# A change to a kernel

A Trainium2 kernel in raw Bass. Each change is traced through the code before it is run; then its result is given, and at the end why.

## The inputs

From the reference program:

~~~python
kernel_name = 'mk_dlrm_tower_d1_rec_r8_e8b203'
~~~

The reference program's inputs, by name, type and shape:

~~~text
dense_ctx: float32 [512, 16]
ids: int32 [512, 48]
tbl_0: float32 [1250, 32]
tbl_1: float32 [125000, 32]
tbl_2: float32 [125000, 32]
tbl_3: float32 [1000, 32]
tbl_4: float32 [125000, 32]
tbl_5: float32 [1000, 32]
tbl_6: float32 [12500, 32]
tbl_7: float32 [1000, 32]
tbl_8: float32 [1250, 32]
tbl_9: float32 [12500, 32]
tbl_10: float32 [1250, 32]
tbl_11: float32 [125000, 32]
tbl_12: float32 [1250, 32]
tbl_13: float32 [1000, 32]
tbl_14: float32 [12500, 32]
tbl_15: float32 [1000, 32]
tbl_16: float32 [1250, 32]
tbl_17: float32 [1000, 32]
tbl_18: float32 [1250, 32]
tbl_19: float32 [1250, 32]
tbl_20: float32 [1250, 32]
tbl_21: float32 [1000, 32]
tbl_22: float32 [12500, 32]
tbl_23: float32 [125000, 32]
tbl_24: float32 [1000, 32]
tbl_25: float32 [12500, 32]
tbl_26: float32 [1000, 32]
tbl_27: float32 [125000, 32]
tbl_28: float32 [1000, 32]
tbl_29: float32 [1000, 32]
tbl_30: float32 [1250, 32]
tbl_31: float32 [12500, 32]
tbl_32: float32 [12500, 32]
tbl_33: float32 [12500, 32]
tbl_34: float32 [1250, 32]
tbl_35: float32 [12500, 32]
tbl_36: float32 [12500, 32]
tbl_37: float32 [1000, 32]
tbl_38: float32 [1250, 32]
tbl_39: float32 [12500, 32]
tbl_40: float32 [1250, 32]
tbl_41: float32 [1250, 32]
tbl_42: float32 [1250, 32]
tbl_43: float32 [1000, 32]
tbl_44: float32 [1250, 32]
tbl_45: float32 [12500, 32]
tbl_46: float32 [12500, 32]
tbl_47: float32 [1250, 32]
W_top1: float32 [208, 512]
b_top1: float32 [512]
W_top2: float32 [512, 256]
b_top2: float32 [256]
W_top3: float32 [256, 1]
L0_rec_W0: float32 [2304, 128]
L0_rec_b0: float32 [128]
L0_rec_W1: float32 [3072, 128]
L0_rec_b1: float32 [128]
~~~

## The kernel

This version passes the check below.

~~~python
import numpy as np
from contextlib import ExitStack
import concourse.bass as bass
from concourse import mybir
F32 = mybir.dt.float32
F32R = mybir.dt.float32r
I32 = mybir.dt.int32
ALU = mybir.AluOpType
ACT = mybir.ActivationFunctionType
AX = mybir.AxisListType
B, F, K, C = 512, 48, 32, 128
HID = C // 2
DENSE = 16
N1, N2 = 512, 256
P = 128
NBLK = B // P
KT = 4
COLS = KT * P
TILES = B * K // COLS
U, V = 8, 16
NA = F // U
NBX, NBY = F // V, HID // V
MIX = NA
SHIFTS = U // 2 + 1
RIGHT = [("x", 1), ("x", 2), ("x", 0), ("x", "mix"), ("y", 0), ("y", 1), ("y", 2), ("y", 3)]
NG, NGX, NGY = len(RIGHT), NBX + 1, NBY
BANKS = 4
assert NGX % BANKS == 0 and NGY % BANKS == 0
PAIRS0 = [((0, 0), (0, 1)), ((0, 1), (2, 3)), ((1, 1), (0, 1)), ((1, 1), (2, 4)), ((2, 3), (0, MIX))]
PAIRS1 = [((NGX + b, NGX + b), (2 * i, 2 * i + 1)) for b in range(NBY) for i in range(NA // 2)]
PAIRS = PAIRS0 + PAIRS1
NP0, NP1, NP = len(PAIRS0), len(PAIRS1), len(PAIRS)
FIRST = [min(j for j in range(NP) if g in PAIRS[j][0]) for g in range(NG)]
LAST = [max(j for j in range(NP) if g in PAIRS[j][0]) for g in range(NG)]
KIND = "PDPNPDPNPDPNPDPNP"
assert len(KIND) == NP
SPLIT = [j for j in range(NP) if KIND[j] != "N"]
NATIVE = [j for j in range(NP) if KIND[j] == "N"]
RING = 6
SLOT = [j % RING for j in range(NP0)] + [j % RING for j in range(NP1)]
assert NP0 <= RING and NP1 % RING == 0
GATHERS_PER_STEP = 7
LOOP_FROM = 5
assert LOOP_FROM % 2 == 1 and TILES % 2 == 0
PE_TRANSPOSE = 3
PE_LEFT = {MIX: 9, 0: 10, 1: 11, 2: 13, 3: 13, 4: 15, 5: 15}
PE_RIGHT = [13, 14, 16, 16, 1, 4, 7, 10]
ACT_ROWS = 0
ACT_HIGH_X = 6
ACT_LEFT = {MIX: 10, 0: 14, 1: 14, 2: 16, 3: 16, 4: NP, 5: NP}
ACT_RELU0 = 8
ACT_RELU1 = 3
DVE_LOW_Y = 9
DVE_LOW_X = 7
DVE_SUM1 = 5
DVE_SUM0 = 1
DVE_LATE = 1
LEFT_ORDER = [MIX, 0, 1, 2, 3, 4, 5]
PICK_RIGHT = {0: NA + 1, 1: NA + 2, 2: NA + 3, 3: NA + 4, "mix": NA + 5}
NPICK = NA + 6
def pair_index(s, j):
    if isinstance(s, int):
        if s == 0:
            return j
        if s == TILES:
            return NP * s - NP1 + j - NP0
    return s * NP + (j - NP1)
def count(kinds, s, j):
    n0 = sum(1 for x in range(NP0) if KIND[x] in kinds)
    n1 = sum(1 for x in range(NP0, NP) if KIND[x] in kinds)
    here = sum(1 for x in range(j + 1) if KIND[x] in kinds)
    if isinstance(s, int):
        if s == 0:
            return here
        if s == TILES:
            here -= n0
    return s * (n0 + n1) + (here - n1)
def group_index(s, g):
    if isinstance(s, int):
        if s == 0:
            return g
        if s == TILES:
            return NG * s - NGY + g - NGX
    return s * NG + (g - NGY)
def before(s, j, here):
    at = s if isinstance(s, int) else LOOP_FROM
    x, y = at, j
    while x >= 0:
        y -= 1
        if y < 0:
            x, y = x - 1, NP - 1
        if x >= 0 and present(x, y) and here(y):
            return pair_index(s, j) - (pair_index(at, j) - pair_index(x, y) - 1)
    return None
def present(s, j):
    if isinstance(s, int):
        return 0 <= s <= TILES and not (s == 0 and j >= NP0) and not (s == TILES and j < NP0)
    return True
def steps(engine, step):
    for s in range(-1, LOOP_FROM):
        step(s, s // 2, s % 2)
    with engine.Fori(0, (TILES - 1 - LOOP_FROM) // 2) as i:
        step(i * 2 + LOOP_FROM, i + LOOP_FROM // 2, 1)
        step(i * 2 + LOOP_FROM + 1, i + LOOP_FROM // 2 + 1, 0)
    for s in (TILES - 1, TILES):
        step(s, s // 2, s % 2)
def has(s, lo, hi):
    return not isinstance(s, int) or lo <= s <= hi
def build(nc, ids, dense, tables, w0, b0, w1, b1, wt1, bt1, wt2, bt2, wt3, pick_c, mix_rows_c, factors_c, out):
    with ExitStack() as ctx:
        def sb(name, shape, dt):
            return ctx.enter_context(nc.sbuf_tensor(name, shape, dt))
        def pb(name, shape, dt):
            return ctx.enter_context(nc.psum_tensor(name, shape, dt))
        def sem(name):
            return ctx.enter_context(nc.semaphore(name))
        mix_rows = sb("mix_rows", [P, 2], I32)
        factors = sb("factors", [P, 2], F32)
        idx = sb("idx", [P, NBLK, F], I32)
        rows = sb("rows", [P, F, NBLK * K], F32)
        rows_t = sb("rows_t", [P, KT, P], F32)
        ident = sb("ident", [P, P], F32)
        pick = sb("pick", [P, NPICK, P], F32R)
        xs = sb("xs", [P, COLS], F32R)
        left = sb("left", [P, 2 * NA + 1, COLS], F32)
        y = sb("y", [P, 2, COLS], F32)
        ys = sb("ys", [P, 2, COLS], F32R)
        z = sb("z", [P, 2, COLS], F32)
        prod = sb("prod", [P, RING, 2, COLS], F32)
        prod_hi = sb("prod_hi", [P, RING, 2, COLS], F32R)
        prod_lo = sb("prod_lo", [P, RING, 2, COLS], F32R)
        w_full = sb("w_full", [P, max(1, len(NATIVE)), 2, C], F32)
        w_hi = sb("w_hi", [P, len(SPLIT), 2, C], F32R)
        w_lo = sb("w_lo", [P, len(SPLIT), 2, C], F32R)
        sums0 = sb("sums0", [P, TILES // 2, P], F32)
        sums1 = sb("sums1", [P, TILES // 2, P], F32)
        bias0 = sb("bias0", [P, 1], F32)
        bias1 = sb("bias1", [P, 1], F32)
        top1 = sb("top1", [P, 2, N1], F32)
        top2 = sb("top2", [P, N1 // P, N2], F32)
        top3 = sb("top3", [P, N2 // P], F32)
        tbias1 = sb("tbias1", [P, N1 // P], F32)
        tbias2 = sb("tbias2", [P, N2 // P], F32)
        dense_in = sb("dense_in", [P, NBLK, DENSE], F32)
        h_in = sb("h_in", [P, 2, B], F32)
        h1 = left[:, 0:N1 // P, :]
        h2 = left[:, NA:NA + N2 // P, :]
        y_out = z[0:1, 0, :]
        pick_f = sums1[:, 0:NPICK, :]
        w0_fg = prod[:, 0:3].rearrange("p r e c -> p (r e c)")[:, 0:NA * NBX * C] \
            .rearrange("p (a b c) -> p a b c", a=NA, b=NBX)
        w0_gf = prod[:, 3:6].rearrange("p r e c -> p (r e c)")[:, 0:NA * NBX * C] \
            .rearrange("p (a b c) -> p a b c", a=NA, b=NBX)
        w1_fh = left[:, 0:NA].rearrange("p a c -> p (a c)").rearrange("p (a b c) -> p a b c", a=NA, b=NBY)
        w0_mix = left[:, NA, 0:2 * C].rearrange("p (o c) -> p o c", o=2)
        def weight(j):
            found = []
            for g, a in zip(*PAIRS[j]):
                of, b = RIGHT[g]
                found.append(w0_mix[:, 0, :] if a == MIX else (w0_fg if of == "x" else w1_fh)[:, a, b, :])
            return found
        acc0 = pb("acc0", [P, COLS], F32)
        acc1 = pb("acc1", [P, COLS], F32)
        right = pb("right", [P, BANKS, COLS], F32)
        stage = pb("stage", [P, 2, COLS], F32)
        ids_in = sem("ids_in")
        gathered = [sem(f"gathered{m}") for m in range(NBLK)]
        w_in = sem("w_in")
        mix_in = sem("mix_in")
        mix_w_in = sem("mix_w_in")
        factors_in = sem("factors_in")
        pick_in = sem("pick_in")
        small_in = sem("small_in")
        dense_inn = sem("dense_inn")
        consts = sem("consts")
        picks = sem("picks")
        pad0 = sem("pad0")
        w_sum = sem("w_sum")
        w_his = sem("w_his")
        w_los = sem("w_los")
        dense_t = sem("dense_t")
        dense_c = sem("dense_c")
        zeroed = sem("zeroed")
        tile_in = sem("tile_in")
        rows_t_ready = sem("rows_t_ready")
        transposed = sem("transposed")
        x_hi = sem("x_hi")
        x_lo = sem("x_lo")
        left_made = sem("left_made")
        left_ready = sem("left_ready")
        right_ready = sem("right_ready")
        multiplied = sem("multiplied")
        hi_ready = sem("hi_ready")
        lo_by_dve = sem("lo_by_dve")
        lo_by_pool = sem("lo_by_pool")
        contracted = sem("contracted")
        y_ready = sem("y_ready")
        y_hi = sem("y_hi")
        y_lo = sem("y_lo")
        z_ready = sem("z_ready")
        summed0 = sem("summed0")
        summed1 = sem("summed1")
        h_ready = sem("h_ready")
        top_mm = sem("top_mm")
        top_act = sem("top_act")
        stored = sem("stored")
        block = ctx.enter_context(nc.Block())
        W_DMAS = U * (2 * NBX + NBY)
        def load_weight(engine, dst, src, u, b):
            engine.dma_start(dst[V * u:V * (u + 1), :, b, :], src[u, b]).then_inc(w_in, 16)
        @block.sync
        def _(sp):
            sp.dma_start(idx[:], ids.rearrange("(m p) f -> p m f", p=P)).then_inc(ids_in, 16)
            sp.dma_start(mix_rows[:], mix_rows_c).then_inc(mix_in, 16)
            sp.dma_start(factors[:], factors_c).then_inc(factors_in, 16)
            sp.dma_start(pick_f, pick_c).then_inc(pick_in, 16)
            for u in range(U):
                for b in range(NBX):
                    load_weight(sp, w0_fg, w0.rearrange("(a u b v) c -> u b v a c", a=NA, u=U, b=NBX), u, b)
                    load_weight(sp, w0_gf, w0.rearrange("(b v a u) c -> u b v a c", b=NBX, v=V, a=NA), u, b)
            sp.dma_start(bias0[:], b0.rearrange("(p o) -> p o", o=1)).then_inc(small_in, 16)
            sp.dma_start(bias1[:], b1.rearrange("(p o) -> p o", o=1)).then_inc(small_in, 16)
            sp.dma_start(tbias1[:], bt1.rearrange("(p n) -> p n", p=P)).then_inc(small_in, 16)
            sp.dma_start(tbias2[:], bt2.rearrange("(p n) -> p n", p=P)).then_inc(small_in, 16)
            sp.dma_start(top3[:], wt3.rearrange("(p n) o -> p (n o)", p=P)).then_inc(small_in, 16)
            sp.dma_start(top2[:], wt2.rearrange("(p n) c -> p n c", p=P)).then_inc(small_in, 16)
            sp.dma_start(top1[:, 1, :], wt1[HID:HID + P, :]).then_inc(small_in, 16)
            sp.dma_start(dense_in[:], dense.rearrange("(m p) d -> p m d", p=P)).then_inc(dense_inn, 16)
            sp.wait_ge(zeroed, 1)
            sp.dma_start(top1[HID:P, 0, :], wt1[0:HID, :]).then_inc(small_in, 16)
            sp.dma_start(top1[0:DENSE, 0, :], wt1[HID + P:HID + P + DENSE, :]).then_inc(small_in, 16)
            sp.wait_ge(top_act, 3)
            sp.dma_start(out.rearrange("b o -> o b"), y_out).then_inc(stored, 16)
            sp.wait_ge(stored, 16)
        @block.gpsimd
        def _(pool):
            def gather(m, f):
                nc.gpsimd.indirect_dma_start(
                    rows[:, f, m * K:(m + 1) * K], None, tables[f],
                    bass.IndirectOffsetOnAxis(ap=idx[:, m, f:f + 1], axis=0)).then_inc(gathered[m], 16)
            pool.wait_ge(ids_in, 16)
            nc.gpsimd.memset(ident[:], 0.0).then_inc(consts, 1)
            pool.wait_ge(consts, 1)
            nc.gpsimd.affine_select(out=ident[:], in_=ident[:], compare_op=ALU.not_equal, fill=1.0, base=0,
                                    pattern=[[-1, P]], channel_multiplier=1).then_inc(consts, 1)
            pool.wait_ge(mix_in, 16)
            for f in range(F):
                gather(0, f)
                if f in (8, 9):
                    nc.gpsimd.indirect_dma_start(
                        w0_mix[:, f - 8, :], None, w0,
                        bass.IndirectOffsetOnAxis(ap=mix_rows[:, f - 8:f - 7], axis=0)).then_inc(mix_w_in, 16)
            def step(s, gathers=()):
                pairs = [j for j in range(NP) if KIND[j] == "P" and present(s, j)]
                gathers = list(gathers)
                for j in pairs:
                    for m, f in gathers[:1]:
                        gather(m, f)
                    gathers = gathers[1:]
                    pool.wait_ge(hi_ready, count("DP", s, j))
                    nc.gpsimd.tensor_tensor(prod_lo[:, SLOT[j]], prod[:, SLOT[j]],
                                            prod_hi[:, SLOT[j]].bitcast(F32), ALU.subtract) \
                        .then_inc(lo_by_pool, 1)
                for m, f in gathers:
                    gather(m, f)
            def admit():
                pool.sem_inc(tile_in, 1)
            pool.wait_ge(gathered[0], 16 * F)
            for t in range(P // (KT * NBLK)):
                admit()
            tiles_per_block = TILES // NBLK
            queue = [(m, f) for m in range(1, NBLK) for f in range(F)]
            last_gather_step = (NBLK - 1) * tiles_per_block
            for s in range(last_gather_step):
                m = s // tiles_per_block + 1
                mine = [q for q in queue if q[0] == m][:GATHERS_PER_STEP]
                queue = [q for q in queue if q not in mine]
                step(s, mine)
                if s % tiles_per_block == tiles_per_block - 2:
                    pool.wait_ge(gathered[m], 16 * F)
                    for t in range(tiles_per_block):
                        admit()
            assert not queue
            with pool.Fori(last_gather_step, TILES) as s:
                step(s)
            step(TILES)
        @block.tensor
        def _(pe):
            pe.wait_ge(consts, 2)
            pe.wait_ge(dense_inn, 16)
            for m in range(NBLK):
                last = nc.tensor.transpose(acc0[0:DENSE, m * P:(m + 1) * P], dense_in[:, m, :], ident[:])
            last.then_inc(dense_t, 1)
            pe.wait_ge(picks, 1)
            pe.wait_ge(w_his, 1)
            pe.wait_ge(w_los, 1)
            pe.wait_ge(dense_c, 1)
            def transpose(t):
                pe.wait_ge(rows_t_ready, t + 1)
                if has(t, 1, TILES):
                    pe.wait_ge(left_ready, t * (NA + 1) - 1)
                for k in range(KT):
                    last = nc.tensor.transpose(stage[:, 0, k * P:(k + 1) * P], rows_t[:, k, :], ident[:])
                last.then_inc(transposed, 1)
            def make_left(t, a):
                n = LEFT_ORDER.index(a)
                if n == 0:
                    pe.wait_ge(x_hi, t + 1)
                    pe.wait_ge(x_lo, t + 1)
                if n >= 2:
                    pe.wait_ge(left_ready, t * (NA + 1) + n - 1)
                elif n == 0 and has(t, 1, TILES):
                    pe.wait_ge(left_ready, t * (NA + 1))
                nc.tensor.matmul(stage[:, (1 + n) % 2, :], pick[:, a, :], xs[:], start=True, stop=True) \
                    .then_inc(left_made, 1)
            def make_right(s, par, g):
                done = before(s, FIRST[g], lambda j: any(x != g and (x - g) % BANKS == 0 for x in PAIRS[j][0]))
                if done is not None:
                    pe.wait_ge(multiplied, done)
                if g == NGX:
                    pe.wait_ge(y_hi, s)
                    pe.wait_ge(y_lo, s)
                src = xs[:] if g < NGX else ys[:, (par + 1) % 2, :]
                nc.tensor.matmul(right[:, g % BANKS, :], pick[:, PICK_RIGHT[RIGHT[g][1]], :], src,
                                 start=True, stop=True).then_inc(right_ready, 1)
            def contract(s, j):
                layer = int(j >= NP0)
                acc = (acc0, acc1)[layer][:]
                first, final = (j == 0, j == NP0 - 1) if layer == 0 else (j == NP0, j == NP - 1)
                if j == 0 and has(s, 1, TILES):
                    pe.wait_ge(y_ready, s)
                    pe.wait_ge(y_hi, s)
                if j == NP0 and has(s, 2, TILES):
                    pe.wait_ge(z_ready, s - 1)
                slot = SLOT[j]
                if KIND[j] == "N":
                    pe.wait_ge(multiplied, pair_index(s, j) + 1)
                    n = NATIVE.index(j)
                    for e in range(2):
                        last = nc.tensor.matmul(acc, w_full[:, n, e, :], prod[:, slot, e, :],
                                                start=(first and e == 0), stop=(final and e == 1))
                else:
                    n = SPLIT.index(j)
                    pe.wait_ge(hi_ready, count("DP", s, j))
                    for e in range(2):
                        nc.tensor.matmul(acc, w_hi[:, n, e, :], prod_hi[:, slot, e, :],
                                         start=(first and e == 0), stop=False)
                        nc.tensor.matmul(acc, w_lo[:, n, e, :], prod_hi[:, slot, e, :], start=False, stop=False)
                    if KIND[j] == "D":
                        pe.wait_ge(lo_by_dve, count("D", s, j))
                    else:
                        pe.wait_ge(lo_by_pool, count("P", s, j))
                    for e in range(2):
                        last = nc.tensor.matmul(acc, w_hi[:, n, e, :], prod_lo[:, slot, e, :],
                                                start=False, stop=(final and e == 1))
                last.then_inc(contracted, 1)
            def step(s, half, par):
                for j in range(NP):
                    for ahead in (0, 1):
                        t = s + ahead
                        if not has(t, 0, TILES - 1):
                            continue
                        here = j + NP * (1 - ahead)
                        if PE_TRANSPOSE == here:
                            transpose(t)
                        for a in LEFT_ORDER:
                            if PE_LEFT[a] == here:
                                make_left(t, a)
                        for g in range(NGX):
                            if PE_RIGHT[g] == here:
                                make_right(t, (par + ahead) % 2, g)
                    for g in range(NGX, NG):
                        if PE_RIGHT[g] == j and has(s, 1, TILES):
                            make_right(s, par, g)
                    if present(s, j):
                        contract(s, j)
            steps(pe, step)
            pe.wait_ge(small_in, 16 * 9)
            pe.wait_ge(h_ready, 3)
            banks = [acc0[:], acc1[:], stage[:, 0, :], stage[:, 1, :]]
            for n in range(N1 // P):
                for c in range(2):
                    last = nc.tensor.matmul(banks[n], top1[:, c, :].rearrange("p (m n) -> p n m", m=P)[:, n, :],
                                            h_in[:, c, :], start=(c == 0), stop=(c == 1))
            last.then_inc(top_mm, 1)
            pe.wait_ge(top_act, 1)
            for n in range(N2 // P):
                for c in range(N1 // P):
                    last = nc.tensor.matmul(right[:, n, :],
                                            top2[:, c, :].rearrange("p (m n) -> p n m", m=P)[:, n, :],
                                            h1[:, c, :], start=(c == 0), stop=(c == N1 // P - 1))
            last.then_inc(top_mm, 1)
            pe.wait_ge(top_act, 2)
            for c in range(N2 // P):
                last = nc.tensor.matmul(right[0:1, 2, :], top3[:, c:c + 1], h2[:, c, :],
                                        start=(c == 0), stop=(c == N2 // P - 1))
            last.then_inc(top_mm, 1)
        @block.vector
        def _(dve):
            nc.vector.memset(rows_t[:], 0.0).then_inc(pad0, 1)
            nc.vector.memset(top1[:, 0, :], 0.0)
            nc.vector.memset(h_in[:, 0, :], 0.0).then_inc(zeroed, 1)
            dve.wait_ge(pick_in, 16)
            nc.vector.tensor_copy(pick[:], pick_f).then_inc(picks, 1)
            dve.wait_ge(zeroed, 1)
            dve.wait_ge(dense_t, 1)
            nc.vector.tensor_copy(h_in[0:DENSE, 0, :], acc0[0:DENSE, :]).then_inc(dense_c, 1)
            dve.wait_ge(w_in, 16 * W_DMAS)
            for b in range(NBX):
                nc.vector.tensor_tensor(w0_fg[:, 0:2 * b + 1, b, :], w0_fg[:, 0:2 * b + 1, b, :],
                                        w0_gf[:, 0:2 * b + 1, b, :], ALU.add).then_inc(w_sum, 1)
            dve.wait_ge(mix_w_in, 32)
            nc.vector.tensor_tensor(w0_mix[:, 0, :], w0_mix[:, 0, :], w0_mix[:, 1, :], ALU.add).then_inc(w_sum, 1)
            dve.wait_ge(factors_in, 16)
            dve.wait_ge(w_sum, NBX + 1)
            for b in range(NBX):
                nc.vector.tensor_scalar(w0_fg[:, 2 * b, b, :], w0_fg[:, 2 * b, b, :], factors[:, 0:1], None,
                                        ALU.mult).then_inc(w_sum, 1)
            nc.vector.tensor_scalar(w0_mix[:, 0, :], w0_mix[:, 0, :], factors[:, 1:2], None, ALU.mult) \
                .then_inc(w_sum, 1)
            dve.wait_ge(w_his, 1)
            for n, j in enumerate(SPLIT):
                for e, w in enumerate(weight(j)):
                    last = nc.vector.tensor_tensor(w_lo[:, n, e, :], w, w_hi[:, n, e, :].bitcast(F32),
                                                   ALU.subtract)
            last.then_inc(w_los, 1)
            def low_x(t):
                dve.wait_ge(x_hi, t + 1)
                nc.vector.tensor_tensor(xs[HID:P, :], stage[0:HID, 0, :], xs[0:HID, :].bitcast(F32),
                                        ALU.subtract).then_inc(x_lo, 1)
            def low_y(s, par):
                dve.wait_ge(y_hi, s + 1)
                dve.wait_ge(y_ready, s + 1)
                nc.vector.tensor_tensor(ys[HID:P, par, :], y[0:HID, par, :], ys[0:HID, par, :].bitcast(F32),
                                        ALU.subtract).then_inc(y_lo, 1)
            def multiply(s, par, j):
                g, a = PAIRS[j]
                if j in FIRST:
                    dve.wait_ge(right_ready, group_index(s, max(g)) + 1)
                if j < NP0:
                    dve.wait_ge(left_ready, s * (NA + 1) + max(LEFT_ORDER.index(x) for x in a) + 1)
                free = before(s, j, lambda x: SLOT[x] == SLOT[j])
                if free is not None:
                    dve.wait_ge(contracted, free)
                t_par = par if j < NP0 else 1 - par
                at = [2 * NA if x == MIX else t_par * NA + x for x in a]
                x = g[0] % BANKS
                if g[0] == g[1]:
                    r = right[:, x, :].unsqueeze(1).broadcast_to([P, 2, COLS])
                else:
                    r = right[:, x:x + 2, :]
                nc.vector.tensor_tensor(prod[:, SLOT[j]], r, left[:, at[0]:at[1] + 1:at[1] - at[0], :],
                                        ALU.mult).then_inc(multiplied, 1)
            def low(s, j):
                dve.wait_ge(hi_ready, count("DP", s, j))
                nc.vector.tensor_tensor(prod_lo[:, SLOT[j]], prod[:, SLOT[j]],
                                        prod_hi[:, SLOT[j]].bitcast(F32), ALU.subtract).then_inc(lo_by_dve, 1)
            def sum_over_k(src, dst):
                return nc.vector.tensor_reduce(dst, src.rearrange("p t (k b) -> p b (t k)", k=KT), AX.X, ALU.add)
            def sum0(s, half):
                dve.wait_ge(y_ready, s)
                sum_over_k(y[HID:P], sums0[HID:P, bass.ds(half - 1, 1), :].rearrange("p o b -> p (o b)")) \
                    .then_inc(summed0, 1)
            def sum1(s, half):
                dve.wait_ge(z_ready, s - 1)
                sum_over_k(z[:], sums1[:, bass.ds(half - 1, 1), :].rearrange("p o b -> p (o b)")) \
                    .then_inc(summed1, 1)
            def step(s, half, par):
                late = []
                for j in range(NP):
                    if present(s, j):
                        multiply(s, par, j)
                    while late and (late[0] <= j - DVE_LATE or not present(s, j)):
                        low(s, late.pop(0))
                    if present(s, j) and KIND[j] == "D":
                        late.append(j)
                    if j == DVE_SUM0 and par == 0 and has(s, 2, TILES):
                        sum0(s, half)
                    if j == DVE_SUM1 and par == 1 and has(s, 3, TILES):
                        sum1(s, half)
                    if j == DVE_LOW_Y and has(s, 0, TILES - 1):
                        low_y(s, par)
                    if j == DVE_LOW_X and has(s, -1, TILES - 2):
                        low_x(s + 1)
                while late:
                    low(s, late.pop(0))
            steps(dve, step)
            per = TILES // 2 // NBLK
            dve.wait_ge(summed0, TILES // 2)
            dve.wait_ge(dense_c, 1)
            nc.vector.tensor_reduce(h_in[HID:P, 0, :].rearrange("p (m b) -> p m b", m=NBLK),
                                    sums0[HID:P].rearrange("p (m t) b -> p m b t", t=per),
                                    AX.X, ALU.add).then_inc(h_ready, 1)
            sum1(TILES + 1, TILES // 2)
            dve.wait_ge(summed1, TILES // 2)
            nc.vector.tensor_reduce(h_in[:, 1, :].rearrange("p (m b) -> p m b", m=NBLK),
                                    sums1[:].rearrange("p (m t) b -> p m b t", t=per),
                                    AX.X, ALU.add).then_inc(h_ready, 2)
        @block.scalar
        def _(act):
            for u in range(U):
                for b in range(NBY):
                    load_weight(act, w1_fh, w1.rearrange("(a u b v) c -> u b v a c", a=NA, u=U, b=NBY), u, b)
            act.wait_ge(w_sum, 2 * (NBX + 1))
            for j in range(NP):
                for e, w in enumerate(weight(j)):
                    if j in NATIVE:
                        last = nc.scalar.copy(w_full[:, NATIVE.index(j), e, :], w)
                    else:
                        last = nc.scalar.copy(w_hi[:, SPLIT.index(j), e, :], w)
            last.then_inc(w_his, 1)
            act.wait_ge(pad0, 1)
            act.wait_ge(small_in, 16 * 9)
            act.wait_ge(w_los, 1)
            def take_rows(t):
                act.wait_ge(tile_in, t + 1)
                if has(t, 1, TILES):
                    act.wait_ge(transposed, t)
                nc.scalar.copy(rows_t[:, :, 0:F],
                               rows[:, :, bass.ds(t * KT, KT)].rearrange("p f k -> p k f")) \
                    .then_inc(rows_t_ready, 1)
            def high_x(t):
                act.wait_ge(transposed, t + 1)
                if has(t, 1, TILES):
                    act.wait_ge(right_ready, group_index(t - 1, NGX - 1) + 1)
                nc.scalar.copy(xs[0:HID, :], stage[0:HID, 0, :]).then_inc(x_hi, 1)
            def store_left(t, par, a):
                n = LEFT_ORDER.index(a)
                act.wait_ge(left_made, t * (NA + 1) + n + 1)
                if a == MIX:
                    if has(t, 1, TILES):
                        act.wait_ge(multiplied, pair_index(t - 1, NP0 - 1) + 1)
                elif has(t, 2, TILES):
                    act.wait_ge(multiplied, pair_index(t - 1, NP - NA // 2 + a // 2) + 1)
                at = 2 * NA if a == MIX else par * NA + a
                nc.scalar.copy(left[:, at, :], stage[:, (1 + n) % 2, :]).then_inc(left_ready, 1)
            def high(s, j):
                act.wait_ge(multiplied, pair_index(s, j) + 1)
                nc.scalar.copy(prod_hi[:, SLOT[j]], prod[:, SLOT[j]]).then_inc(hi_ready, 1)
            def relu0(s, half, par):
                act.wait_ge(contracted, pair_index(s, NP0 - 1) + 1)
                if has(s, 2, TILES):
                    act.wait_ge(summed0, half)
                    act.wait_ge(right_ready, group_index(s - 1, NG - 1) + 1)
                    act.wait_ge(y_lo, s - 1)
                nc.scalar.activation(ys[0:HID, par, :], acc0[0:HID, :], ACT.Relu, bias=bias0[0:HID]) \
                    .then_inc(y_hi, 1)
                nc.scalar.activation(y[:, par, :], acc0[:], ACT.Relu, bias=bias0[:]).then_inc(y_ready, 1)
            def relu1(s, half, par):
                act.wait_ge(contracted, pair_index(s - 1, NP - 1) + 1)
                if has(s, 4, TILES + 1):
                    act.wait_ge(summed1, half - 1)
                nc.scalar.activation(z[:, par, :], acc1[:], ACT.Relu, bias=bias1[:]).then_inc(z_ready, 1)
            def step(s, half, par):
                for j in range(NP):
                    if KIND[j] != "N" and present(s, j):
                        high(s, j)
                    if j == ACT_RELU1 and has(s, 2, TILES):
                        relu1(s, half, par)
                    if j == ACT_RELU0 and has(s, 0, TILES - 1):
                        relu0(s, half, par)
                    for ahead in (0, 1):
                        t = s + ahead
                        if not has(t, 0, TILES - 1):
                            continue
                        here = j + NP * (1 - ahead)
                        if ACT_ROWS == here:
                            take_rows(t)
                        if ACT_HIGH_X == here:
                            high_x(t)
                        for a in LEFT_ORDER:
                            if ACT_LEFT[a] == here:
                                store_left(t, (par + ahead) % 2, a)
            steps(act, step)
            relu1(TILES + 1, (TILES + 1) // 2, (TILES + 1) % 2)
            banks = [acc0[:], acc1[:], stage[:, 0, :], stage[:, 1, :]]
            act.wait_ge(top_mm, 1)
            for n in range(N1 // P):
                last = nc.scalar.activation(h1[:, n, :], banks[n], ACT.Relu, bias=tbias1[:, n:n + 1])
            last.then_inc(top_act, 1)
            act.wait_ge(top_mm, 2)
            for n in range(N2 // P):
                last = nc.scalar.activation(h2[:, n, :], right[:, n, :], ACT.Relu, bias=tbias2[:, n:n + 1])
            last.then_inc(top_act, 1)
            act.wait_ge(top_mm, 3)
            nc.scalar.copy(y_out, right[0:1, 2, :]).then_inc(top_act, 1)
def constants():
    picks = np.zeros((P, NPICK, P), np.float32)
    mix_rows = np.zeros((P, 2), np.int32)
    factors = np.ones((P, 2), np.float32)
    def set_pick(n, p, feature):
        picks[feature, n, p] = picks[HID + feature, n, p] = 1.0
    for p in range(P):
        for a in range(NA):
            set_pick(a, p, U * a + p // V)
        for b in range(NBY):
            set_pick(PICK_RIGHT[b], p, V * b + p % V)
        d, i, block = p // (U * NBX), p // NBX % U, p % NBX
        if d < SHIFTS:
            f, g = V * block + U + i, V * block + U + (i + d) % U
            set_pick(MIX, p, f)
            set_pick(PICK_RIGHT["mix"], p, g)
            mix_rows[p] = f * F + g, g * F + f
            factors[p, 1] = 0.5 if d in (0, U // 2) else 1.0
        factors[p, 0] = 0.5 if p % V < U else 1.0
    return picks, mix_rows, factors
def kernel(**inputs):
    import concourse.bacc as bacc
    from concourse.bass_utils import run_bass_kernel_spmd
    nc = bacc.Bacc("TRN2", target_bir_lowering=False, num_devices=1)
    arrays = {}
    def put(name, a=None):
        a = np.ascontiguousarray(inputs[name] if a is None else a)
        arrays["in_" + name] = a
        return nc.dram_tensor("in_" + name, a.shape, mybir.dt.from_np(a.dtype), kind="ExternalInput").ap()
    out = nc.dram_tensor("out_y", (B, 1), F32, kind="ExternalOutput").ap()
    tables = [put(f"tbl_{f}") for f in range(F)]
    picks, mix_rows, factors = constants()
    build(nc, put("ids"), put("dense_ctx"), tables, put("L0_rec_W0"), put("L0_rec_b0"), put("L0_rec_W1"),
          put("L0_rec_b1"), put("W_top1"), put("b_top1"), put("W_top2"), put("b_top2"), put("W_top3"),
          put("picks", picks), put("mix_rows", mix_rows), put("factors", factors), out)
    r = run_bass_kernel_spmd(nc, [arrays], core_ids=[0])
    return r.results[0]["out_y"]
~~~

## The check

Each version is built for the chip and then run in the instruction-level simulator with its race detector on. The run must end, and the outputs must be finite and agree with the reference within bounds. A version can fail by a data race, a semaphore race, a deadlock, NaN or inf, wrong values, a read of memory that it has not written, or a refusal by the build. The simulator fills memory that was never written with NaN and refuses most reads of bytes that still belong to an earlier tile. The race detector takes semaphore waits and drains, with what follows from them, as order. Queue order serves between TensorE's matmuls and transposes, except in the row-tile case below; on another engine it does not order a compute instruction's write after an earlier compute instruction's read, whatever the distance. It also counts as data races, when nothing orders them, two engines on one PSUM bank and 32-partition quadrant, reads included; two matmuls from different row tiles of one tiling mode into one bank and quadrant; and two Pool instructions in which different Q7 cores both read or both write the same 16 partitions, the cores being counted from each operand's start partition. A wait on an engine's compute instruction covers its earlier compute instructions. Most reads of SBUF or PSUM bytes last written under another tensor's name are refused, padding included.

## Change 1, to the kernel above

~~~diff
--- before.py
+++ after.py
@@ -40,14 +40,18 @@
 SLOT = [j % RING for j in range(NP0)] + [j % RING for j in range(NP1)]
 assert NP0 <= RING and NP1 % RING == 0
 GATHERS_PER_STEP = 7
+ROW_BLOCKS = 2
+TPB = TILES // NBLK
+LEFTS = 3
+SP_LOOP_FROM = 5
 LOOP_FROM = 5
-assert LOOP_FROM % 2 == 1 and TILES % 2 == 0
+assert LOOP_FROM % 2 == 1 and TILES % 2 == 0 and (TILES - SP_LOOP_FROM) % LEFTS == 0 and SP_LOOP_FROM >= LEFTS
 PE_TRANSPOSE = 3
-PE_LEFT = {MIX: 9, 0: 10, 1: 11, 2: 13, 3: 13, 4: 15, 5: 15}
+PE_MIX = 9
 PE_RIGHT = [13, 14, 16, 16, 1, 4, 7, 10]
 ACT_ROWS = 0
 ACT_HIGH_X = 6
-ACT_LEFT = {MIX: 10, 0: 14, 1: 14, 2: 16, 3: 16, 4: NP, 5: NP}
+ACT_MIX = 10
 ACT_RELU0 = 8
 ACT_RELU1 = 3
 DVE_LOW_Y = 9
@@ -55,9 +59,9 @@
 DVE_SUM1 = 5
 DVE_SUM0 = 1
 DVE_LATE = 1
-LEFT_ORDER = [MIX, 0, 1, 2, 3, 4, 5]
-PICK_RIGHT = {0: NA + 1, 1: NA + 2, 2: NA + 3, 3: NA + 4, "mix": NA + 5}
-NPICK = NA + 6
+PICK_RIGHT = {0: 0, 1: 1, 2: 2, 3: 3, "mix": 4}
+PICK_MIX = 5
+NPICK = 6
 def pair_index(s, j):
     if isinstance(s, int):
         if s == 0:
@@ -117,12 +121,14 @@
         mix_rows = sb("mix_rows", [P, 2], I32)
         factors = sb("factors", [P, 2], F32)
         idx = sb("idx", [P, NBLK, F], I32)
-        rows = sb("rows", [P, F, NBLK * K], F32)
+        rows = sb("rows", [P, F, ROW_BLOCKS * K], F32)
         rows_t = sb("rows_t", [P, KT, P], F32)
         ident = sb("ident", [P, P], F32)
         pick = sb("pick", [P, NPICK, P], F32R)
         xs = sb("xs", [P, COLS], F32R)
-        left = sb("left", [P, 2 * NA + 1, COLS], F32)
+        x_full = sb("x_full", [HID, COLS], F32)
+        left = sb("left", [P, LEFTS * NA, COLS], F32)
+        left_mix = sb("left_mix", [P, COLS], F32)
         y = sb("y", [P, 2, COLS], F32)
         ys = sb("ys", [P, 2, COLS], F32R)
         z = sb("z", [P, 2, COLS], F32)
@@ -165,6 +171,9 @@
         stage = pb("stage", [P, 2, COLS], F32)
         ids_in = sem("ids_in")
         gathered = [sem(f"gathered{m}") for m in range(NBLK)]
+        x_stored = sem("x_stored")
+        x_saved = sem("x_saved")
+        left_in = sem("left_in")
         w_in = sem("w_in")
         mix_in = sem("mix_in")
         mix_w_in = sem("mix_w_in")
@@ -186,8 +195,8 @@
         transposed = sem("transposed")
         x_hi = sem("x_hi")
         x_lo = sem("x_lo")
-        left_made = sem("left_made")
-        left_ready = sem("left_ready")
+        mix_made = sem("mix_made")
+        mix_ready = sem("mix_ready")
         right_ready = sem("right_ready")
         multiplied = sem("multiplied")
         hi_ready = sem("hi_ready")
@@ -205,9 +214,10 @@
         top_act = sem("top_act")
         stored = sem("stored")
         block = ctx.enter_context(nc.Block())
+        x_dram = nc.dram_tensor("x_dram", (LEFTS, F, COLS), F32, kind="Internal").ap()
         W_DMAS = U * (2 * NBX + NBY)
         def load_weight(engine, dst, src, u, b):
-            engine.dma_start(dst[V * u:V * (u + 1), :, b, :], src[u, b]).then_inc(w_in, 16)
+            engine.dma_start(dst[u:P:U, :, b, :], src[u, b]).then_inc(w_in, 16)
         @block.sync
         def _(sp):
             sp.dma_start(idx[:], ids.rearrange("(m p) f -> p m f", p=P)).then_inc(ids_in, 16)
@@ -229,6 +239,19 @@
             sp.wait_ge(zeroed, 1)
             sp.dma_start(top1[HID:P, 0, :], wt1[0:HID, :]).then_inc(small_in, 16)
             sp.dma_start(top1[0:DENSE, 0, :], wt1[HID + P:HID + P + DENSE, :]).then_inc(small_in, 16)
+            def save_and_copy(tile, slot):
+                sp.wait_ge(x_stored, tile(1, 1))
+                sp.dma_start(x_dram[slot], x_full[0:F, :]).then_inc(x_saved, 16)
+                sp.wait_ge(x_saved, tile(16, 16))
+                for v in range(V):
+                    sp.dma_start(left[U * v:U * (v + 1), slot * NA:(slot + 1) * NA, :],
+                                 x_dram[slot].rearrange("(a u) c -> u a c", u=U)).then_inc(left_in, 16)
+            for t in range(SP_LOOP_FROM):
+                save_and_copy(lambda a, b, t=t: a * t + b, t % LEFTS)
+            with sp.Fori(0, (TILES - SP_LOOP_FROM) // LEFTS) as i:
+                for n in range(LEFTS):
+                    save_and_copy(lambda a, b, n=n: i * (a * LEFTS) + (a * (SP_LOOP_FROM + n) + b),
+                                  (SP_LOOP_FROM + n) % LEFTS)
             sp.wait_ge(top_act, 3)
             sp.dma_start(out.rearrange("b o -> o b"), y_out).then_inc(stored, 16)
             sp.wait_ge(stored, 16)
@@ -236,7 +259,7 @@
         def _(pool):
             def gather(m, f):
                 nc.gpsimd.indirect_dma_start(
-                    rows[:, f, m * K:(m + 1) * K], None, tables[f],
+                    rows[:, f, m % ROW_BLOCKS * K:(m % ROW_BLOCKS + 1) * K], None, tables[f],
                     bass.IndirectOffsetOnAxis(ap=idx[:, m, f:f + 1], axis=0)).then_inc(gathered[m], 16)
             pool.wait_ge(ids_in, 16)
             nc.gpsimd.memset(ident[:], 0.0).then_inc(consts, 1)
@@ -266,19 +289,20 @@
             def admit():
                 pool.sem_inc(tile_in, 1)
             pool.wait_ge(gathered[0], 16 * F)
-            for t in range(P // (KT * NBLK)):
+            for t in range(TPB):
                 admit()
-            tiles_per_block = TILES // NBLK
             queue = [(m, f) for m in range(1, NBLK) for f in range(F)]
-            last_gather_step = (NBLK - 1) * tiles_per_block
+            last_gather_step = (NBLK - 1) * TPB
             for s in range(last_gather_step):
-                m = s // tiles_per_block + 1
+                m = s // TPB + 1
                 mine = [q for q in queue if q[0] == m][:GATHERS_PER_STEP]
                 queue = [q for q in queue if q not in mine]
+                if mine and mine[0][1] == 0 and m >= ROW_BLOCKS:
+                    pool.wait_ge(rows_t_ready, (m - ROW_BLOCKS + 1) * TPB)
                 step(s, mine)
-                if s % tiles_per_block == tiles_per_block - 2:
+                if s % TPB == TPB - 2:
                     pool.wait_ge(gathered[m], 16 * F)
-                    for t in range(tiles_per_block):
+                    for t in range(TPB):
                         admit()
             assert not queue
             with pool.Fori(last_gather_step, TILES) as s:
@@ -298,21 +322,19 @@
             def transpose(t):
                 pe.wait_ge(rows_t_ready, t + 1)
                 if has(t, 1, TILES):
-                    pe.wait_ge(left_ready, t * (NA + 1) - 1)
+                    pe.wait_ge(x_stored, t)
+                    pe.wait_ge(x_hi, t)
+                    pe.wait_ge(x_lo, t)
                 for k in range(KT):
                     last = nc.tensor.transpose(stage[:, 0, k * P:(k + 1) * P], rows_t[:, k, :], ident[:])
                 last.then_inc(transposed, 1)
-            def make_left(t, a):
-                n = LEFT_ORDER.index(a)
-                if n == 0:
-                    pe.wait_ge(x_hi, t + 1)
-                    pe.wait_ge(x_lo, t + 1)
-                if n >= 2:
-                    pe.wait_ge(left_ready, t * (NA + 1) + n - 1)
-                elif n == 0 and has(t, 1, TILES):
-                    pe.wait_ge(left_ready, t * (NA + 1))
-                nc.tensor.matmul(stage[:, (1 + n) % 2, :], pick[:, a, :], xs[:], start=True, stop=True) \
-                    .then_inc(left_made, 1)
+            def make_mix(t):
+                pe.wait_ge(x_hi, t + 1)
+                pe.wait_ge(x_lo, t + 1)
+                if has(t, 1, TILES):
+                    pe.wait_ge(mix_ready, t)
+                nc.tensor.matmul(stage[:, 1, :], pick[:, PICK_MIX, :], xs[:], start=True, stop=True) \
+                    .then_inc(mix_made, 1)
             def make_right(s, par, g):
                 done = before(s, FIRST[g], lambda j: any(x != g and (x - g) % BANKS == 0 for x in PAIRS[j][0]))
                 if done is not None:
@@ -363,9 +385,8 @@
                         here = j + NP * (1 - ahead)
                         if PE_TRANSPOSE == here:
                             transpose(t)
-                        for a in LEFT_ORDER:
-                            if PE_LEFT[a] == here:
-                                make_left(t, a)
+                        if PE_MIX == here:
+                            make_mix(t)
                         for g in range(NGX):
                             if PE_RIGHT[g] == here:
                                 make_right(t, (par + ahead) % 2, g)
@@ -425,32 +446,42 @@
                                                    ALU.subtract)
             last.then_inc(w_los, 1)
             def low_x(t):
+                dve.wait_ge(x_stored, t + 1)
                 dve.wait_ge(x_hi, t + 1)
-                nc.vector.tensor_tensor(xs[HID:P, :], stage[0:HID, 0, :], xs[0:HID, :].bitcast(F32),
+                nc.vector.tensor_tensor(xs[HID:P, :], x_full[:], xs[0:HID, :].bitcast(F32),
                                         ALU.subtract).then_inc(x_lo, 1)
             def low_y(s, par):
                 dve.wait_ge(y_hi, s + 1)
                 dve.wait_ge(y_ready, s + 1)
                 nc.vector.tensor_tensor(ys[HID:P, par, :], y[0:HID, par, :], ys[0:HID, par, :].bitcast(F32),
                                         ALU.subtract).then_inc(y_lo, 1)
-            def multiply(s, par, j):
+            def multiply(s, lb, j):
                 g, a = PAIRS[j]
                 if j in FIRST:
                     dve.wait_ge(right_ready, group_index(s, max(g)) + 1)
-                if j < NP0:
-                    dve.wait_ge(left_ready, s * (NA + 1) + max(LEFT_ORDER.index(x) for x in a) + 1)
+                if j == 0:
+                    dve.wait_ge(left_in, 16 * V * (s + 1))
+                if MIX in a:
+                    dve.wait_ge(mix_ready, s + 1)
                 free = before(s, j, lambda x: SLOT[x] == SLOT[j])
                 if free is not None:
                     dve.wait_ge(contracted, free)
-                t_par = par if j < NP0 else 1 - par
-                at = [2 * NA if x == MIX else t_par * NA + x for x in a]
+                if MIX in a:
+                    for e in range(2):
+                        last = nc.vector.tensor_tensor(
+                            prod[:, SLOT[j], e, :], right[:, g[e] % BANKS, :],
+                            left_mix[:] if a[e] == MIX else one(left, lb[0] * NA + a[e]), ALU.mult)
+                    last.then_inc(multiplied, 1)
+                    return
                 x = g[0] % BANKS
                 if g[0] == g[1]:
                     r = right[:, x, :].unsqueeze(1).broadcast_to([P, 2, COLS])
                 else:
                     r = right[:, x:x + 2, :]
-                nc.vector.tensor_tensor(prod[:, SLOT[j]], r, left[:, at[0]:at[1] + 1:at[1] - at[0], :],
-                                        ALU.mult).then_inc(multiplied, 1)
+                two = left[:, bass.ds(lb[j >= NP0] * NA + a[0], 2, a[1] - a[0]), :]
+                nc.vector.tensor_tensor(prod[:, SLOT[j]], r, two, ALU.mult).then_inc(multiplied, 1)
+            def one(tensor, n):
+                return tensor[:, bass.ds(n, 1), :].rearrange("p o c -> p (o c)")
             def low(s, j):
                 dve.wait_ge(hi_ready, count("DP", s, j))
                 nc.vector.tensor_tensor(prod_lo[:, SLOT[j]], prod[:, SLOT[j]],
@@ -467,9 +498,10 @@
                     .then_inc(summed1, 1)
             def step(s, half, par):
                 late = []
+                lb = (s % LEFTS, (s + LEFTS - 1) % LEFTS)
                 for j in range(NP):
                     if present(s, j):
-                        multiply(s, par, j)
+                        multiply(s, lb, j)
                     while late and (late[0] <= j - DVE_LATE or not present(s, j)):
                         low(s, late.pop(0))
                     if present(s, j) and KIND[j] == "D":
@@ -517,23 +549,21 @@
                 if has(t, 1, TILES):
                     act.wait_ge(transposed, t)
                 nc.scalar.copy(rows_t[:, :, 0:F],
-                               rows[:, :, bass.ds(t * KT, KT)].rearrange("p f k -> p k f")) \
+                               rows[:, :, bass.ds(t % (ROW_BLOCKS * TPB) * KT, KT)].rearrange("p f k -> p k f")) \
                     .then_inc(rows_t_ready, 1)
             def high_x(t):
                 act.wait_ge(transposed, t + 1)
                 if has(t, 1, TILES):
                     act.wait_ge(right_ready, group_index(t - 1, NGX - 1) + 1)
                 nc.scalar.copy(xs[0:HID, :], stage[0:HID, 0, :]).then_inc(x_hi, 1)
-            def store_left(t, par, a):
-                n = LEFT_ORDER.index(a)
-                act.wait_ge(left_made, t * (NA + 1) + n + 1)
-                if a == MIX:
-                    if has(t, 1, TILES):
-                        act.wait_ge(multiplied, pair_index(t - 1, NP0 - 1) + 1)
-                elif has(t, 2, TILES):
-                    act.wait_ge(multiplied, pair_index(t - 1, NP - NA // 2 + a // 2) + 1)
-                at = 2 * NA if a == MIX else par * NA + a
-                nc.scalar.copy(left[:, at, :], stage[:, (1 + n) % 2, :]).then_inc(left_ready, 1)
+                if has(t, 1, TILES):
+                    act.wait_ge(x_saved, 16 * t)
+                nc.scalar.copy(x_full[:], stage[0:HID, 0, :]).then_inc(x_stored, 1)
+            def store_mix(t):
+                act.wait_ge(mix_made, t + 1)
+                if has(t, 1, TILES):
+                    act.wait_ge(multiplied, pair_index(t - 1, NP0 - 1) + 1)
+                nc.scalar.copy(left_mix[:], stage[:, 1, :]).then_inc(mix_ready, 1)
             def high(s, j):
                 act.wait_ge(multiplied, pair_index(s, j) + 1)
                 nc.scalar.copy(prod_hi[:, SLOT[j]], prod[:, SLOT[j]]).then_inc(hi_ready, 1)
@@ -568,9 +598,8 @@
                             take_rows(t)
                         if ACT_HIGH_X == here:
                             high_x(t)
-                        for a in LEFT_ORDER:
-                            if ACT_LEFT[a] == here:
-                                store_left(t, (par + ahead) % 2, a)
+                        if ACT_MIX == here:
+                            store_mix(t)
             steps(act, step)
             relu1(TILES + 1, (TILES + 1) // 2, (TILES + 1) % 2)
             banks = [acc0[:], acc1[:], stage[:, 0, :], stage[:, 1, :]]
@@ -591,18 +620,16 @@
     def set_pick(n, p, feature):
         picks[feature, n, p] = picks[HID + feature, n, p] = 1.0
     for p in range(P):
-        for a in range(NA):
-            set_pick(a, p, U * a + p // V)
         for b in range(NBY):
-            set_pick(PICK_RIGHT[b], p, V * b + p % V)
+            set_pick(PICK_RIGHT[b], p, V * b + p // U)
         d, i, block = p // (U * NBX), p // NBX % U, p % NBX
         if d < SHIFTS:
             f, g = V * block + U + i, V * block + U + (i + d) % U
-            set_pick(MIX, p, f)
+            set_pick(PICK_MIX, p, f)
             set_pick(PICK_RIGHT["mix"], p, g)
             mix_rows[p] = f * F + g, g * F + f
             factors[p, 1] = 0.5 if d in (0, U // 2) else 1.0
-        factors[p, 0] = 0.5 if p % V < U else 1.0
+        factors[p, 0] = 0.5 if p // U < U else 1.0
     return picks, mix_rows, factors
 def kernel(**inputs):
     import concourse.bacc as bacc
~~~

### Trace

1. Hunks in order.
- Constants: `ROW_BLOCKS=2`, `TPB=8`, `LEFTS=3`, `SP_LOOP_FROM=5`; `PE_MIX=9`, `ACT_MIX=10`; `NPICK=6`.
- Buffers: `rows` [128,48,64], `x_full` [64,512], `left` 18 slots, `left_mix`.
- Semaphores: `x_stored`, `x_saved`, `left_in`, `mix_made`, `mix_ready`.
- `x_dram` (3,48,512); weight loads go to `dst[u:P:U]`.
- SP: `save_and_copy` per tile.
- Pool: gathers into a ring of two blocks, with a wait on `rows_t_ready`.
- PE: new waits in `transpose`; `make_left` becomes `make_mix` into `stage[:,1]`.
- DVE: `low_x` reads `x_full`; `multiply` indexes `left` by `s % 3`.
- ACT: ring index in `take_rows`; copy into `x_full`; `store_mix`.
- `constants`: partition layout swapped.

2. Space, bytes per partition. `rows` 24576→12288, `pick` 6144→3072, `left` 26624→36864, `x_full` +2048, `left_mix` +2048. Net −15360+14336 = −1024. PSUM stays at 1+1+4+2 banks. The assert holds: (32−5)%3 = 0.

3. Layout. Partition p is now 8v+u. `dst[u:P:U]` names 16 partitions, matching the v axis of `src[u, b]`. The copy writes `left[8v+u, slot*6+a]` from `x_dram[slot]` row 8a+u. The right pick is feature `V*b + p//U` = 16b+v. The half factor applies for `p // U < U`, that is v<8. Weight row, left feature and right feature agree. The mix rows, picks and `factors[:,1]` keep their own layout, and pair 4 multiplies `right[:,2]` by left a=0 and `right[:,3]` by `left_mix`.

4. Is the stepped partition slice legal? The Trainium skill, "DMA: Bandwidth & Descriptors", warns that the partition comes from dim 0 only and that later dims stepping whole partitions mis-address. Here the step of 8 sits in dim 0; the later dims (a, c) stay in the row. On a dim-0 step above one for a DMA the Trainium skill does not say. Different u give disjoint partitions and different b disjoint columns, so the 80 loads share no byte, and `w_in` still ends at 1280.

5. SP numbering. Loop tile T = 3i+5+n, i = 0..8: first 5, last 31. `tile(1,1)` = T+1, `tile(16,16)` = 16T+16, slot (5+n)%3 = T%3. DVE reads slot s%3 for layer 0 and (s+2)%3 for layer 1. At s=1: slots 1 and 0. At s=16: 1 and 0 (tiles 16, 15). At s=32: layer 1 reads slot 1, tile 31. Highest index 2·6+5 = 17 < 18; pair (2,4) reads offsets 2 and 4. Inside the loop these are register expressions; the builder's handling of `% 3` and of the third `bass.ds` argument is not among the printed lines.

6. Can `left_in` be met by the wrong tile? DVE waits 256(s+1) at j=0 of step s; 16 DMAs × 16 = 256 per tile, final value 8192. The same skill page warns that later DMAs on a shared semaphore can fill the count. Tile s+1's DMAs follow `sp.wait_ge(x_stored, s+2)`. That increment comes from `high_x(s+1)`, ACT step s, j=6, issued after the wait of `high(s,0)` on `multiplied` ≥ `pair_index(s,0)+1`. That multiply follows DVE's `left_in` wait. For s=0: `multiplied` ≥ 1, then `x_stored` 2. No DMA of tile s+1 is in flight before the wait passes.

7. `x_saved`. SP waits 16(T+1) after its single save. ACT waits 16t before writing `x_full` for tile t. The next increment needs `x_stored` t+1, which follows that ACT wait. One DMA in flight at a time.

8. Overwriting `left`. Tile T writes slot T%3, last read for tile T−3 in DVE step T−2, layer 1. `x_stored` T+1 comes in ACT step T−1 after a wait on `multiplied` for pair (T−1,0), which covers all DVE work of step T−2. Tile 3: slot 0, read in step 1, written after pair (2,0). Tile 31 likewise after pair (30,0). First trips: slot 0 holds `w1_fh` and index 6 holds `w0_mix`. ACT reads end at `w_his`, DVE waits on it and raises `w_los`, and `act.wait_ge(w_los, 1)` precedes every `x_stored`. At the end `h1` and `h2` are written after `top_mm`, behind `h_ready` 3, behind the `left_in` wait of 8192.

9. `x_dram`. The read follows `sp.wait_ge(x_saved, ...)`. All 48 rows of the slot are written by the save. The rewrite at tile T needs tile T−3's copies finished: DVE saw them in step T−3, and the chain `multiplied` → `x_stored` → SP carries that order.

10. `x_full` and `stage[:,0]`. ACT writes all 64 partitions from `stage[0:64,0]`; rows 48..63 come from the zeroed columns of `rows_t`. Does the write for tile t pass `low_x(t−1)`'s read? `high_x` waits `transposed` t+1, and `transpose(t)` waits `x_lo` t. The save's read is closed by `x_saved` 16t. The transposes wait `x_stored` t, covering both ACT reads of the bank; DVE no longer touches it. Both SBUF inputs of `low_x` start at partition 0, as the VectorE quadrant rule needs. Its write to `xs[64:128]` follows `x_hi`, which follows `right_ready` for group 3 of tile t−1, issued on PE after `make_mix(t−1)`.

11. Mix path. `make_mix(t)` waits `mix_ready` t before rewriting `stage[:,1]`; `store_mix` waits `mix_made` t+1 and `multiplied` for pair (t−1,4), the only reader of `left_mix`. Pair 4 waits `mix_ready` s+1. Its two instructions write disjoint halves of the slot, each with one PSUM input, and the increment on the second covers the first.

12. Removed waits. The `x_hi`/`x_lo` waits survive in `make_mix` (j=9), ahead of `make_right` at j=13..16. Did DVE's `left_ready` wait guard the first write of `prod` over `w0_fg`? `right_ready` does: PE waited `w_his` and `w_los` first. The `multiplied` waits of `store_left` guarded only `left`, covered in step 8.

13. Rows ring. `t % 16 * 4`: tile 7→28, 8→32, 15→60, 16→0, 31→60; top 64. Block 2 overwrites columns 0..31 at s=8 after `rows_t_ready` ≥ 8 (tiles 0..7); block 3 overwrites 32..63 at s=16 after ≥ 16. Gathers take 7 steps (7·7 ≥ 48), so admission stays at s=6, 14, 22.

14. Cycles. Tile 7 is taken in ACT step 6 and tile 15 in step 14 after Pool's admission at s=6, both before Pool needs them. `transpose(t)` in step t−1 needs `low_x(t−1)` from DVE step t−2. `left_in` for step s needs ACT step s−1, j=6. Every new wait points to an earlier step.

15. Weighing. No unordered access, ambiguous count, cycle or layout error shows in the printed lines. The riskiest new access is the DMA into `left` with its shared `left_in`, closed by `act.wait_ge(multiplied, pair_index(s, j) + 1)` in `high` ahead of `x_stored`. Open points are the stepped-partition DMA, the register `% 3` with a stepped `bass.ds`, and a count of 8192; these could bring a build refusal but are not shown to. The version is expected to pass.

Verdict before the run: it passes the check (chance of passing: 60 in 100).

### Result

The version passed the check.

## Why change 1 passed

A near version failed with a data race:

~~~text
PsumBankConflict: PSUM bank conflict (core 0): DVE READ(stage) and the earlier Activation READ(stage) both use PSUM bank 6, partitions 0-31, and nothing orders them: the earlier instruction is Activation instruction #69 and engine DVE is only synchronized with Activation instructions through #68.
Prior Instruction I-3648 : ACT TensorCopy out=[dt.float32@x_full_set:[[512, 64], [1, 512]]] in=[dt.float32@stage_set:[[1024, 64], [1, 512]]]  update:S[x_stored]++1
[cut]
~~~

From that version to this one (the hunks that bear on the fault; 4 others are left out):

~~~diff
--- before.py
+++ after.py
@@ -454,6 +447,7 @@
             last.then_inc(w_los, 1)
             def low_x(t):
+                dve.wait_ge(x_stored, t + 1)
                 dve.wait_ge(x_hi, t + 1)
-                nc.vector.tensor_tensor(xs[HID:P, :], stage[0:HID, 0, :], xs[0:HID, :].bitcast(F32),
+                nc.vector.tensor_tensor(xs[HID:P, :], x_full[:], xs[0:HID, :].bitcast(F32),
                                         ALU.subtract).then_inc(x_lo, 1)
             def low_y(s, par):
~~~

The weak spot is the bank behind `stage[:, 0, :]`. The change adds a second ScalarE read of it in `high_x`, `nc.scalar.copy(x_full[:], stage[0:HID, 0, :])`, issued after the copy that raises `x_hi`.

The near version's `low_x` still read `stage[0:HID, 0, :]` on VectorE behind `dve.wait_ge(x_hi, t + 1)` alone. That wait covers the first copy, not the second. The message shows this: I-3648, the copy into `x_full` that updates `x_stored`, is Activation instruction #69, and DVE was synchronized only through #68, on bank 6, partitions 0-31. The DVE instruction is cut from the message; `low_x` is likely it, being the only VectorE read of `stage`.

The rule comes from the Trainium skill, "PSUM — Partial Sum Buffer": two engines on one bank and quadrant collide, read against read included. The message applies the same rule. In the original kernel the same `low_x` lines were safe because the copy raising `x_hi` was ScalarE's only read of that bank between the transpose and `low_x`.

This version adds `dve.wait_ge(x_stored, t + 1)` and reads `x_full[:]` from SBUF, so VectorE leaves the bank and its new read follows the write. Either line should end the conflict, but the new source needs the wait; neither alone was run. A simulator pass settles nothing about the chip.

The trace in hindsight. Step 10 decided it: it saw that VectorE no longer touches the `stage` bank and that `transpose` waits on `x_stored`. It did not quote `dve.wait_ge(x_stored, t + 1)`, the line that orders `low_x`'s read of `x_full` after ScalarE's write, and step 15 ranked `left_in` as the riskiest access instead. One traced sentence is false, step 14's "Every new wait points to an earlier step": `dve.wait_ge(x_stored, t + 1)` in `low_x(t)` (DVE step t−1, j=7) waits on `high_x(t)` of the same step (ACT, j=6), and `act.wait_ge(mix_made, t + 1)` in `store_mix(t)` (j=10) waits on `make_mix(t)` of the same step (PE, j=9). Each points to an earlier j of the same step, so no cycle follows and the verdict is unaffected. Steps 4 and 5 rested on builder behaviour that is not printed. The result settles, for the build and simulator only, the stepped-partition DMA `dst[u:P:U, :, b, :]`, the register `s % LEFTS` with a stepped `bass.ds`, and the `left_in` count of 8192.

To carry over. When a change adds a second read of a PSUM tile on one engine, check that every other engine's read of that bank and quadrant is ordered against both reads, for instance by a wait on the semaphore of the last such read, or that the engine no longer reads the bank; read against read counts as a conflict when nothing orders the two.
